# A change to a kernel

A Trainium2 kernel in raw Bass. Each change is traced through the code before it is run; then its result is given, and at the end why.

## The inputs

From the reference program:

~~~python
kernel_name = 'mk_flamingo_gated_d1_seqx_r4_9b02d5'
~~~

The reference program's inputs, by name, type and shape:

~~~text
x: float32 [1, 2048, 256]
ctx_1024: float32 [1, 1601, 256]
g_xattn: float32 [1]
g_ffn: float32 [1]
L0_xattn_ln_l_w: float32 [256]
L0_xattn_ln_l_b: float32 [256]
L0_xattn_ln_c_w: float32 [256]
L0_xattn_ln_c_b: float32 [256]
L0_xattn_Wq: float32 [256, 1024]
L0_xattn_Wkv: float32 [256, 2048]
L0_xattn_Wo: float32 [1024, 256]
L0_xattn_bo: float32 [256]
L0_ffn_w_gate: float32 [768, 256]
L0_ffn_w_up: float32 [768, 256]
L0_ffn_w_down: float32 [256, 768]
~~~

## The kernel

This version passes the check below. Parts that the changes do not touch are left out, as marked.

~~~python
from contextlib import ExitStack
import concourse.bass as bass
from concourse import mybir
ALU = mybir.AluOpType
ACT = mybir.ActivationFunctionType
AX_X = mybir.AxisListType.X
F32 = mybir.dt.float32
F32R = mybir.dt.float32r
I16 = mybir.dt.int16
I32 = mybir.dt.int32
U16T = mybir.dt.uint16
P = 128
N, S, DM = 2048, 1601, 256
# ... lines 14 to 16 left out
KT = DM // P
PAIRS = H // 2
NB = 512
NBS = N // NB
NT = N // P
# ... lines 22 to 27 left out
SB = -(-S // NB)
LN3 = ST + NT
SEGS = PAIRS * NBS
# ... lines 31 to 43 left out
EPS = 1e-5
# ... lines 45 to 48 left out
ROOT_MAGIC = 1597463007.0
NEWTON = 3
WMAX = 7.0
U16 = 65536.0
FT = FF // P
# ... lines 54 to 77 left out
        self.t0 = t0
# ... lines 79 to 82 left out
def ctx_at(t):
    return t if t < 4 else t + 4
def lat_at(t):
    return t + 4 if t < 4 else t + ST
# ... lines 87 to 107 left out
def segment_jobs(t):
    if t == 0:
        jobs = [(0, ("k", 0, 1)), (0, ("v", 0, 1)), (0, ("cT", 2, 0)), (0, ("cT", 2, 1)),
                (2, ("k", 0, 2)), (2, ("v", 0, 2)), (2, ("cT", 3, 0)), (2, ("cT", 3, 1)),
                (4, ("k", 0, 3)), (4, ("v", 0, 3)), (4, ("lT", 1, 0)), (4, ("lT", 1, 1)),
                (6, ("q", 1)), (6, ("lT", 2, 0)), (6, ("lT", 2, 1)), (6, ("k", 1, 0)),
                (8, ("v", 1, 0)), (8, ("lT", 3, 0)), (8, ("lT", 3, 1))]
# ... lines 115 to 119 left out
        jobs += [(0, ("q", t + 1))]
    for s in y_segments(t):
        jobs += [(0, ("y", s, 0)), (0, ("y", s, 1))]
    if turn_in(t) is not None:
        jobs += [(0, ("den", DENS[turn_in(t)][0]))]
    jobs += [(0, ("wT", m, j)) for m, j in WT_AT.get(t, [])]
    if t % 2 == 0:
# ... lines 127 to 134 stand in the diff
    return {key: n for n, key in enumerate(order)}
JOBS = job_table()
def bank_of(key):
    return JOBS[key] % 2
def place_of(key, seg):
    return JOBS[key] // 2
def attention_ffn(nc, x, ctx_rows, g_xattn, g_ffn, ln_l_w, ln_l_b, ln_c_w, ln_c_b,
                  Wq, Wkv, Wo, bo, w_gate, w_up, w_down, out):
# ... lines 143 to 145 left out
    with ExitStack() as ctx:
        def sb(name, shape, dt=F32, stack=ctx):
            return stack.enter_context(nc.sbuf_tensor(name, shape, dt))
        def sem(name):
            return ctx.enter_context(nc.semaphore(name))
        xacc = sb("xacc", [P, NT, DM])
        z = sb("z", [P, NT, DM])
        ident = sb("ident", [P, P])
        ones = sb("ones", [P, P])
        gates = sb("gates", [P, 2])
        tg = sb("tg", [P, 2])
        cols = sb("cols", [P, 4, KT])
        bo_t = sb("bo_t", [P, DM])
        pick = sb("pick", [P, 2])
        stats = sb("stats", [P, LN3 + NT, 6])
        mv = sb("mv", [P, LN3 + NT, 2])
# ... lines 162 to 168 left out
        wdT = sb("wdT", [P, 2, FT, DM], F32R)
# ... lines 170 to 173 left out
        with ExitStack() as att:
# ... lines 175 to 194 left out
            wo_raw = sb("wo_raw", [P, 2, DM], stack=att)
            wo_g = sb("wo_g", [P, 2, DM], stack=att)
# ... lines 197 to 200 left out
            cblocks = [e_flat[:, 4 * 2 * NB:5 * 2 * NB], acc[:, 1, :, :].rearrange("p h n -> p (h n)"),
                       acc[:, 2, :, :].rearrange("p h n -> p (h n)"), e_flat[:, 5 * 2 * NB:5 * 2 * NB + DM]]
            cblocks = [a.rearrange("p (t d) -> p t d", d=DM) for a in cblocks]
        with ExitStack() as ffn:
# ... lines 205 to 210 left out
            with ExitStack() as first:
                hT = sb("hT", [P, 2, KT, N], F32R, stack=first)
                up = sb("up", [P, FT, N], stack=first)
            ui = sb("ui", [P, FT, N], I16, stack=ffn)
            sb("pad2", [P, (2 * KT * N - FT * N // 2)], stack=ffn)
            ohl = sb("ohl", [P, 2, 2, FT, DM], F32R, stack=ffn)
            oi = sb("oi", [P, 2, FT, DM], I16, stack=ffn)
        zf = z[:, :, :].rearrange("p t d -> p (t d)")
        hi16 = zf[:, 0:N].bitcast(I16)
        sg = zf[:, 0:2 * FC].rearrange("p (a f n) -> p a f n", a=2, f=2)
        gi = zf[:, 2 * FC:3 * FC].bitcast(I16).rearrange("p (a f n) -> p a f n", a=2, f=2)
        su = zf[:, 3 * FC:4 * FC].bitcast(U16T).rearrange("p (a f n) -> p a f n", a=2, f=2)
        wpiece = [zf[:, FF * n:FF * n + FF] for n in range(5)] + [wdown1[:, :]]
        psum = nc.psum_tensor("ps", [P, 8, NB], F32)
        ps = ctx.enter_context(psum)
# ... lines 226 to 232 stand in the diff
        ctx_norm, lat_norm, lat_root, lat_pool = sem("ctx_norm"), sem("lat_norm"), sem("lat_root"), sem("lat_pool")
        w_inverse, w_scaled, w_round, w_quant = sem("w_inverse"), sem("w_scaled"), sem("w_round"), sem("w_quant")
        tanh_done, wo_scaled, bias_added, bias_scaled = sem("tanh_done"), sem("wo_scaled"), sem("bias_added"), sem("bias_scaled")
        in_wq, in_wkv = sem("in_wq"), sem("in_wkv")
        kvl_stored, klb_landed, vl_landed, wl_mult, wl_done = sem("kvl_stored"), sem("klb_landed"), sem("vl_landed"), sem("wl_mult"), sem("wl_done")
        el_exp, el_clip, el_stored, el_cols_landed = sem("el_exp"), sem("el_clip"), sem("el_stored"), sem("el_cols_landed")
        ebc_landed, el_spread_landed, den_whole, o_fixed, o_part = sem("ebc_landed"), sem("el_spread_landed"), sem("den_whole"), sem("o_fixed"), sem("o_part")
        job_ready = [sem("job_ready0"), sem("job_ready1")]
        job_taken = [sem("job_taken0"), sem("job_taken1")]
        w_high = sem("w_high")
        scores_ready, exp_done, clip_done, pv_done = sem("scores_ready"), sem("exp_done"), sem("clip_done"), sem("pv_done")
        summed = sem("summed")
        o_half, o_out = sem("o_half"), sem("o_out")
        den_landed, inv_done, inv_stored, inv_landed = sem("den_landed"), sem("inv_done"), sem("inv_stored"), sem("inv_landed")
        norm_done, heads_ready = sem("norm_done"), sem("heads_ready")
        y_last_ready, y_last_taken = sem("y_last_ready"), sem("y_last_taken")
        h_norm, h_root, h_top, hT_ready, h_int_a, h_int_v, h_high, h_low = sem("h_norm"), sem("h_root"), sem("h_top"), sem("hT_ready"), sem("h_int_a"), sem("h_int_v"), sem("h_high"), sem("h_low")
        col_ready, spread_ready = sem("col_ready"), sem("spread_ready")
        scale_done = sem("scale_done")
        f1_ready, f1_out = sem("f1_ready"), sem("f1_out")
        gi_scalar, peak_gi, peak_sig, peak_su = sem("gi_scalar"), sem("peak_gi"), sem("peak_sig"), sem("peak_su")
        gi_done, sig_done, su_done = sem("gi_done"), sem("sig_done"), sem("su_done")
        gs_done, gq_done, ui_done, ui_pool, o_done = sem("gs_done"), sem("gq_done"), sem("ui_done"), sem("ui_pool"), sem("o_done")
        oi_done, o_high, o_low = sem("oi_done"), sem("o_high"), sem("o_low")
        f2_ready, f2_out, stored = sem("f2_ready"), sem("f2_out"), sem("stored")
# ... lines 258 to 289 left out
            else:
                eng.wait_ge(ui_done, e - 1)
        @block.sync
        def _(sp):
            def load_ctx(b):
                sp.dma_start(cblocks[b],
                             ctx_rows[0, b * NB:(b + 1) * NB, :].rearrange("(t p) d -> p t d", p=P)).then_inc(in_ctx[b], 16)
# ... lines 297 to 309 stand in the diff
                                 w[:, bass.ds(P * p + at, P)].rearrange("(k q) n -> q k n", q=P)).then_inc(w_loaded[parity], 16)
# ... lines 311 to 316 stand in the diff
                load_x(b)
            load_pair(1, 1)
            sp.wait_ge(in_x[NBS - 1], 16)
            for k in range(KT):
                sp.dma_start(wkv_all[k], Wkv[P * k:P * k + P, :]).then_inc(in_wkv, 16)
            sp.dma_start(wq_all[:, :, :], Wq.rearrange("(k p) n -> p k n", k=KT)).then_inc(in_wq, 16)
            def turn_last_key_weights():
# ... lines 324 to 327 left out
                sp.dma_start(ebc[:, :, :].rearrange("p a n -> p (a n)"),
                             kvl_rows[0:2, :].rearrange("(o a) n -> o (a n)", o=1).to_broadcast([P, 2 * NB])).then_inc(klb_landed, 16)
                sp.dma_start(vl[:, :], kvl_rows[2:4, :].rearrange("a (q p) -> p (a q)", p=P),
                             allow_slow_non_contiguous=True).then_inc(vl_landed, 16)
            def store_last_key():
# ... lines 333 to 337 left out
                for h in range(2):
                    sp.dma_start(el_cols[:, h, :], el_rows[b, 2 * p + h, :].rearrange("(q p) -> p q", p=P),
                                 allow_slow_non_contiguous=True).then_inc(el_cols_landed, 16)
            def load_last_key(t, j):
                p, b = ORDER[t]
                sp.wait_ge(wl_mult, KT)
                for h in range(2):
                    sp.dma_start(ebc[DH * h:DH * h + DH, j, :],
                                 el_rows[b, 2 * p + h:2 * p + h + 1, :].to_broadcast([DH, NB])).then_inc(ebc_landed, 16)
            def load_ffn_weights():
                await_taken(sp, ("lT", NBS - 1, 1))
                for n, w in enumerate((w_gate, w_up)):
                    sp.dma_start(zf[:, n * FT * DM:(n + 1) * FT * DM].rearrange("p (t d) -> p t d", d=DM),
                                 w.rearrange("(t p) d -> p t d", p=P)).then_inc(in_w, 16)
                for n in range(KT):
                    sp.dma_start(wpiece[4 + n], w_down[P * n:P * n + P, :]).then_inc(in_w, 16)
            def turn_denominator(i):
# ... lines 355 to 374 left out
                for j in range(len(segs)):
                    for h in range(2):
                        sp.dma_start(rden[DH * h:DH * h + DH, j, :],
                                     inv_rows[2 * j + h:2 * j + h + 1, :].to_broadcast([DH, NB])).then_inc(inv_landed, 16)
# ... lines 379 to 396 left out
                    sp.dma_start(out[0, t * P:(t + w) * P, :].rearrange("(t p) d -> p t d", p=P),
                                 z[:, t:t + w, :]).then_inc(stored, 16)
            sp.wait_ge(stored, 16 * (GROUPS + 1))
        @block.gpsimd
        def _(pool):
            pool.memset(ident[:, :], 0.0).then_inc(ident_zero, 1)
            pool.wait_ge(ident_zero, 1)
# ... lines 404 to 410 stand in the diff
            for t in range(4, NT):
                n = lat_at(t)
                pool.tensor_scalar(z[:, t, :], xacc[:, t, :], lnt[:, 1, n:n + 1], lnt[:, 3, n:n + 1],
                                   ALU.mult, ALU.add).then_inc(lat_pool, 1)
            pool.wait_ge(lat_norm, 4)
            pool.wait_ge(lat_pool, NT - 4)
            def run(seg):
                t0 = seg.t0
                p, b = ORDER[t0]
                if b == 0:
# ... lines 421 to 423 left out
                    pool.tensor_tensor(wo_g[:, p % 2, :], wo_raw[:, p % 2, :], tg[:, 0:1].to_broadcast([P, DM]),
                                       ALU.mult).then_inc(wo_scaled, 1)
            segments(pool, run)
            for e in range(FCH):
                pool.wait_ge(sig_done, e + 1)
                if e >= 2:
                    pool.wait_ge(gs_done, e - 1)
                pool.tensor_scalar(su[:, e % 2, :, :], sg[:, e % 2, :, :], U16, 1.0, ALU.mult, ALU.mult).then_inc(su_done, 1)
                if e == 1:
                    pool.wait_ge(peak_sig, 1)
                    pool.tensor_scalar(peak_u[:, :], peak[:, 1:2], U16, 1.0, ALU.mult, ALU.mult).then_inc(peak_su, 1)
            pool.wait_ge(scale_done, 3)
            for e in range(2):
# ... lines 437 to 443 stand in the diff
                await_job(act, key)
                nc.scalar.activation(dst[:, k, key[1] * NB:key[1] * NB + w], ps_m[:, bank_of(key), 0:w], ACT.Identity,
                                     bias=cols[:, n + 1, k:k + 1], scale=cols[:, n, k:k + 1]).then_inc(job_taken[bank_of(key)], 1)
            def q_take(seg, t):
                key = ("q", t)
                await_job(act, key, seg)
                nc.scalar.copy(qb[:, t % 2, :], ps_m[:, bank_of(key), :]).then_inc(job_taken[bank_of(key)], 1)
            def k_take(seg, p, b):
                key, w = ("k", p, b), cols_of(b)
                await_job(act, key, seg)
                nc.scalar.copy(kb[p % 2][:, b * NB:b * NB + w], ps_m[:, bank_of(key), 0:w]).then_inc(job_taken[bank_of(key)], 1)
            def v_take(seg, p, b):
                key = ("v", p, b)
                await_job(act, key, seg)
                if b < SB - 1:
                    nc.scalar.copy(vb[:, p % 2, 4 * b:4 * b + 4, :],
                                   ps_m[:, bank_of(key), :].rearrange("p (t n) -> p t n", n=P)).then_inc(job_taken[bank_of(key)], 1)
                else:
                    nc.scalar.copy(vb[:, p % 2, FULL, :], ps_m[:, bank_of(key), 0:P]).then_inc(job_taken[bank_of(key)], 1)
            def ctx_take(b):
                for k in range(KT):
                    take_T(("cT", b, k), ctxT, 2, min(NB, CTXW - b * NB))
# ... lines 466 to 476 stand in the diff
                nc.scalar.copy(w_at(m, 0, j), ps_m[:, bank_of(key), :]).then_inc(w_high, 1)
            def den_take(seg, i):
                key = ("den", DENS[i][0])
                await_job(act, key, seg)
                if i:
                    act.wait_ge(den_landed, 16 * rows_turned(i))
# ... lines 483 to 512 left out
            def run(seg):
                t0 = seg.t0
                for st in range(steps_of(t0)):
# ... lines 516 to 525 left out
                    if t0 == 0:
                        if st == 0:
                            ctx_take(1)
                        if st in (2, 4, 6):
                            k_take(seg, 0, st // 2)
                            v_take(seg, 0, st // 2)
# ... lines 532 to 535 left out
                        if st == 8:
                            q_take(seg, 1)
                            lat_take(2)
                            k_take(seg, 1, 0)
                        if st == 10:
                            v_take(seg, 1, 0)
# ... lines 542 to 544 left out
                    if st == 2:
                        if t0 == 2:
                            el_take()
                        for p, b in kv_blocks(t0):
                            k_take(seg, p, b)
                            v_take(seg, p, b)
# ... lines 551 to 572 left out
            for j in range(KT * NBS):
                k, b = j % KT, j // KT
                if k == 0:
                    act.wait_ge(hT_ready, max(j, 6) + 1)
                    nc.scalar.activation(h_piece(j), ps[:, j, :], ACT.Copy, scale=fsc[:, 0, 2:3]).then_inc(h_int_a, 1)
                act.wait_ge((h_int_a, h_int_v)[k], b + 1)
                nc.scalar.copy(hT[:, 0, k, b * NB:(b + 1) * NB], h_piece(j)).then_inc(h_high, 1)
            half = FT * NBS
            def f1_take(c):
                m, f, b = f1_place(c)
                act.wait_ge(f1_ready, c + 1)
                nc.scalar.copy((gt, up)[m][:, f, b * NB:(b + 1) * NB], ps[:, c % 7, :]).then_inc(f1_out, 1)
            for c in range(half):
                f1_take(c)
            for e in range(FCH):
# ... lines 588 to 600 left out
                f1_take(half + 2 * e)
                f1_take(half + 2 * e + 1)
# ... lines 603 to 622 left out
        @block.vector
        def _(dve):
            chain = [0]
            def link(ins):
                chain[0] += 1
                ins.then_inc(dve_chain, 1)
                dve.wait_ge(dve_chain, chain[0])
# ... lines 630 to 636 stand in the diff
                    ins = dve.bn_aggr(mv[0:a.shape[0], at + n, :], stats[0:a.shape[0], at + n, :])
                link(ins)
            def inverse_root(*spans):
                for first, end, c1, c0 in spans:
# ... lines 641 to 648 stand in the diff
                    link(dve.scalar_tensor_tensor(out=y, in0=u, scalar=1.5, in1=y, op0=ALU.add, op1=ALU.mult))
            def normalise(at, src, dst, done):
                for n, (a, b) in enumerate(zip(src, dst)):
                    r = a.shape[0]
                    dve.tensor_scalar(b, a, mv[0:r, at + n, 0:1], lnt[0:r, 1, at + n:at + n + 1],
# ... lines 654 to 675 stand in the diff
                chain[0] += 1
                ins.then_inc(dve_chain, 1)
            def rows_of_block(b):
                return [xacc[:, t, :] for t in range(4 * b, 4 * b + 4)]
            def h_tops(b):
                dve.wait_ge(h_norm, 4 * b + 4)
                top(fst[:, 0, 2 * b:2 * b + 2],
                    z[:, 4 * b:4 * b + 4, :].rearrange("p (a t) d -> p a (t d)", a=2)).then_inc(h_top, 1)
            def norm_piece(t0, st, place):
                if (t0, st, place) in ((SEGS - 3, 4, 1), (SEGS - 2, 4, 1), (SEGS - 1, 3, 1)):
                    b = t0 - (SEGS - 3)
                    for half in range(2):
# ... lines 688 to 697 stand in the diff
            link(dve.memset(ones[:, :], 1.0))
            dve.memset(wl[:, :, H:QB], 0.0)
            dve.wait_ge(ident_done, 1)
            link(dve.tensor_tensor(pick[:, :], ident[:, 0:2 * QB:QB], ident[:, 2 * QB:4 * QB:QB], ALU.add))
            link(dve.memset(mv[:, ctx_at(ST - 1), :], 1.0))
# ... lines 703 to 721 stand in the diff
            def w_scales(n):
                w = PREP[n]
                blocks = wpiece[w].rearrange("p (n e) -> p n e", e=QB)
                dve.wait_ge(in_w, 64)
                link(top(wsc[:, w, 0, :], blocks))
                link(dve.tensor_scalar(wsc[:, w, 1, :], wsc[:, w, 0, :], 1.0 / WMAX, 1e-12, ALU.mult, ALU.max))
                dve.reciprocal(wsc[:, w, 2, :], wsc[:, w, 1, :]).then_inc(w_inverse, 1)
            def w_integers(n):
                w = PREP[n]
                dve.wait_ge(w_scaled, n + 1)
                dve.tensor_scalar(wpiece[w], wpiece[w], MAGIC, MAGIC, ALU.add, ALU.subtract).then_inc(w_round, 1)
# ... lines 733 to 737 left out
            def w_multiply(n, row, ready, done):
                w = PREP[n]
                blocks = wpiece[w].rearrange("p (n e) -> p n e", e=QB)
                dve.wait_ge(ready, n + 1)
                dve.tensor_tensor(blocks, blocks, wsc[:, w, row, :].unsqueeze(2).to_broadcast([P, WBLK, QB]),
                                  ALU.mult).then_inc(done, 1)
            def add_e(seg, st):
# ... lines 745 to 752 left out
                dve.tensor_tensor(acc[:, t0 % 3, :, :], a, e_buf[:, tiles_to(t0, st) % E_BUFS, :, :], ALU.add).then_inc(summed, 1)
            def by_rows(t, st):
                return t == SEGS - 1 and ROWS_AT <= st < ROWS_AT + 2
            def add_shared(t):
# ... lines 757 to 761 left out
                dve.tensor_tensor(a, a, e_buf[rows, tiles_to(even, FULL) % E_BUFS, :, :], ALU.add).then_inc(summed, 1)
            def w_last_key(k):
                dve.wait_ge(klb_landed, 16)
                dve.wait_ge(in_wq, 16)
                dve.tensor_tensor(wq_all[:, k, :], wq_all[:, k, :], ebc[:, :, :].rearrange("p a n -> p (a n)"), ALU.mult).then_inc(wl_mult, 1)
            def w_last_key_sum(k):
                dve.wait_ge(wl_mult, k + 1)
                dve.tensor_reduce(wl[:, k, 0:H], wq_all[:, k, :].rearrange("p (h d) -> p h d", d=DH), AX_X, ALU.add).then_inc(wl_done, 1)
# ... lines 770 to 772 left out
            def add_bias(b):
# ... lines 774 to 776 left out
                dve.tensor_tensor(rows, rows, bo_t[:, :].unsqueeze(1).to_broadcast([P, 4, DM]), ALU.add).then_inc(bias_added, 1)
            def invert_spread(i):
# ... lines 779 to 781 left out
                dve.tensor_tensor(den_spread[0:rows, :], den_spread[0:rows, :], el_spread[0:rows, :], ALU.add).then_inc(den_whole, 1)
                dve.wait_ge(den_whole, i + 1)
                dve.reciprocal(inv_spread[0:rows, :], den_spread[0:rows, :]).then_inc(inv_done, 1)
            def add_last_key(t, j):
# ... lines 786 to 789 left out
                dve.scalar_tensor_tensor(out=oT[:, t % 5, :], in0=ebc[:, j, :], scalar=vl[:, p:p + 1], in1=oT[:, t % 5, :],
                                         op0=ALU.mult, op1=ALU.add).then_inc(o_fixed, 1)
            def scale_out(seg, t):
# ... lines 793 to 795 left out
                dve.tensor_tensor(oT[:, t % 5, :], oT[:, t % 5, :], rden[:, DENS[i].index(t), :], ALU.mult).then_inc(norm_done, 1)
            def join_part(t):
# ... lines 798 to 802 left out
                dve.tensor_tensor(oT[:, t % 5, :], ps_o[:, 0, :], oT[:, t % 5, :], ALU.add).then_inc(o_part, 1)
            def join_out(t):
# ... lines 805 to 808 left out
                dve.tensor_tensor(oT[:, t % 5, :], ps_o[:, 1, :], oT[:, t % 5, :], ALU.add).then_inc(o_out, 1)
            def add_y(seg, t, half):
                key = ("y", t, half)
                n0 = 4 * ORDER[t][1] + 2 * half
# ... lines 813 to 816 left out
                dve.tensor_tensor(dst, ps_m[:, bank_of(key), :].rearrange("p (t d) -> p t d", d=DM), dst,
                                  ALU.add).then_inc(job_taken[bank_of(key)], 1)
            def run(seg):
                t0 = seg.t0
                for st in range(steps_of(t0)):
# ... lines 822 to 830 left out
                    elif st == 0 and t0 % 2:
                        add_shared(t0 - 1)
                    elif st == 0 and t0:
                        add_e(Seg(t0 - 1), FULL - 1)
                    elif st == 1 and t0:
# ... lines 836 to 862 left out
                    if st == 2 and PREP0 <= t0 < PREP0 + 3 * len(PREP):
# ... lines 864 to 866 left out
                        elif third == 1:
# ... lines 868 to 885 left out
            for half in range(2):
                dst = xacc[:, n + 2 * half:n + 2 * half + 2, :]
                dve.wait_ge(y_last_ready, half + 1)
                dve.tensor_tensor(dst, ps_s[:, half, :].rearrange("p (t d) -> p t d", d=DM), dst, ALU.add).then_inc(y_last_taken, 1)
# ... lines 890 to 893 left out
            for part in range(2):
                link(dve.tensor_tensor(el_cols[:, :, :], ps_m[:, den_bank, 2 * NBS * part:2 * NBS * part + 2 * NBS]
                                       .rearrange("p (q h) -> p h q", h=2), el_cols[:, :, :], ALU.add))
# ... lines 897 to 899 left out
            for half in range(2):
                dve.wait_ge(heads_ready, half + 1)
                for h in range(2):
                    for q in (2 * half, 2 * half + 1):
                        dve.wait_ge(y_last_taken, (2 if h == 0 else 2 + 4 * half + q % 2 + 1))
                        dve.scalar_tensor_tensor(out=xacc[:, n + q, :], in0=ps[:, 2 + 2 * h + half, DM * (q % 2):DM * (q % 2) + DM],
                                                 scalar=inv_last[:, h, q:q + 1], in1=xacc[:, n + q, :],
# ... lines 907 to 913 stand in the diff
            def scale_of(n, w, pieces, turn):
                top(fsc[:, n:n + w, 0], fst[:, n:n + w, 0:pieces]).then_inc(col_ready, 1)
                dve.wait_ge(spread_ready, turn + 1)
                real, most, raw = pre[:, n:n + w], fmax[:, n:n + w, 0], fmax[:, n:n + w, 1]
                scale, inverse = fsc[:, n:n + w, 1], fsc[:, n:n + w, 2]
                link(top(most, ps[:, 7, 0:P * w].rearrange("p (w q) -> p w q", q=P)))
                link(dve.scalar_tensor_tensor(out=raw, in0=most, scalar=1.0 / QMAX, in1=real, op0=ALU.mult, op1=ALU.mult))
                link(dve.tensor_scalar(scale, raw, 1e-12, None, ALU.max))
                link(dve.reciprocal(inverse, scale))
                dve.tensor_tensor(inverse, inverse, real, ALU.mult).then_inc(scale_done, 1)
# ... lines 924 to 927 left out
            link(dve.tensor_scalar(pre[:, 1:3], pre[:, 1:3], fsc[:, 0, 1:2], None, ALU.mult))
            def h_integers(j):
                dve.wait_ge(hT_ready, max(j, 6) + 1)
                dve.tensor_scalar(h_piece(j), ps[:, j, :], fsc[:, 0, 2:3], None, ALU.mult).then_inc(h_int_v, 1)
# ... lines 932 to 945 left out
            def gate_integers(e):
                if e >= GI_BUFS:
                    dve.wait_ge(gs_done, e + 1 - GI_BUFS)
                dve.tensor_scalar(gi_at(e), chunk(gt, e), fsc[:, 1, 2:3], None, ALU.mult).then_inc(gi_done, 1)
# ... lines 950 to 954 left out
            link(ins)
            scale_of(1, 1, pieces, 1)
            link(dve.tensor_scalar(pre[:, 3:4], fsc[:, 1, 1:2], 1.0 / U16, None, ALU.mult))
# ... lines 958 to 960 left out
            link(gate_peak(FCH - 1))
            link(dve.tensor_reduce(peak[:, 0:1], fst[:, 5, 0:pieces], AX_X, ALU.max))
            dve.tensor_scalar(peak_i[:, :], peak[:, 0:1], fsc[:, 1, 2:3], None, ALU.mult).then_inc(peak_gi, 1)
            for e in range(FCH):
                dve.wait_ge(su_done, e + 1)
                dve.tensor_tensor_reduce(chunk(gt, e), gi_at(e), su[:, e % 2, :, :], -1.0, 0.0, ALU.mult, ALU.max,
# ... lines 967 to 969 left out
                if e == 2:
                    dve.wait_ge(peak_gi, 1)
                    dve.wait_ge(peak_su, 1)
                    dve.tensor_tensor(fst[:, 3, FCH:FCH + 1], peak_i[:, :], peak_u[:, :], ALU.mult)
                ins = f1_top(1, e)
            dve.wait_ge(gs_done, FCH)
            link(ins)
            scale_of(2, 2, pieces, 2)
            link(dve.tensor_tensor(pre[:, 4:5], fsc[:, 3, 1:2], fsc[:, 2, 1:2], ALU.mult))
            for e in range(FCH):
                dve.wait_ge(gq_done, e + 1)
                await_ui(dve, e)
                dve.tensor_tensor(chunk(gt, e), gi_at(e), chunk(ui, e), ALU.mult).then_inc(o_done, 1)
# ... lines 983 to 986 left out
            link(top(fst[:, 4, pieces - 2:pieces], chunk(gt, FCH - 1)))
            scale_of(4, 1, pieces, 3)
            link(dve.scalar_tensor_tensor(out=fsc[:, 4, 3:4], in0=fsc[:, 4, 1:2], scalar=-1.0, in1=tg[:, 1:2],
                                          op0=ALU.mult, op1=ALU.mult))
            def out_integers(g, r0=0, r1=DM):
# ... lines 992 to 994 left out
                dve.tensor_scalar(oi[:, g % 2, :, r0:r1], gt[:, :, DM * g + r0:DM * g + r1], fsc[:, 4, 2:3], None,
                                  ALU.mult).then_inc(oi_done, 1)
# ... lines 997 to 1001 left out
            def result(g):
                dve.wait_ge(f2_ready, g + 1)
                dve.scalar_tensor_tensor(out=z[:, 2 * g:2 * g + 2, :], in0=ps[:, g % 4, :].rearrange("p (t d) -> p t d", d=DM),
                                         scalar=fsc[:, 4, 3:4], in1=xacc[:, 2 * g:2 * g + 2, :],
                                         op0=ALU.mult, op1=ALU.add).then_inc(f2_out, 1)
            def last_result(m):
                g = GROUPS - 1
                dve.wait_ge(f2_ready, g + 1 + m)
                dve.scalar_tensor_tensor(out=z[:, 2 * g + m, :], in0=ps[:, (g + m) % 4, 0:DM], scalar=fsc[:, 4, 3:4],
                                         in1=xacc[:, 2 * g + m, :], op0=ALU.mult, op1=ALU.add).then_inc(f2_out, 1)
# ... lines 1012 to 1023 left out
        def _(pe):
# ... lines 1025 to 1029 left out
            def transposes(key, tiles, apart=P):
                bank = bank_free(key)
                for i, (r, src) in enumerate(tiles):
                    ins = pe.transpose(bank[:, apart * i:apart * i + r], src, ident[0:r, 0:r])
                ins.then_inc(job_ready[bank_of(key)], 1)
            def q_job(seg, t, at):
# ... lines 1036 to 1038 left out
                if t < NBS:
                    await_all_taken(pe, [("lT", b, k) for k in range(KT)])
# ... lines 1041 to 1043 left out
            def k_job(seg, p, b, at):
                key, w = ("k", p, b), cols_of(b)
                bank = bank_free(key, seg)
                pe.wait_ge(w_loaded[at[0]], at[1])
                if p == 0:
                    await_all_taken(pe, [("cT", b, k) for k in range(KT)])
                for k in range(KT):
                    ins = pe.matmul(bank[:, 0:w], wst[:, at[0], 1, k, :], ctxT[:, k, b * NB:b * NB + w], start=(k == 0), stop=(k == KT - 1))
                ins.then_inc(job_ready[bank_of(key)], 1)
            def v_job(seg, p, b, at):
                key = ("v", p, b)
                bank = bank_free(key, seg)
                for i, st in enumerate(range(4 * b, min(4 * b + 4, ST))):
                    for k in range(KT):
                        ins = pe.matmul(bank[:, P * i:P * i + P], ctxT[:, k, P * st:P * st + P], wst[:, at[0], 2, k, :],
                                        start=(k == 0), stop=(k == KT - 1))
                ins.then_inc(job_ready[bank_of(key)], 1)
# ... lines 1061 to 1088 left out
            def y_job(seg, t, half):
                key = ("y", t, half)
# ... lines 1091 to 1095 left out
                for m in range(2):
                    n0 = P * (2 * half + m)
                    ins = pe.matmul(bank[:, DM * m:DM * m + DM], oT[:, t % 5, n0:n0 + P], wo_g[:, p % 2, :], start=True, stop=True)
                ins.then_inc(job_ready[bank_of(key)], 1)
            def y_last(t, half):
                pe.wait_ge(norm_done, SEGS - 1)
                pe.wait_ge(exp_done, tiles_to(SEGS))
                for m in range(2):
                    n0 = P * (2 * half + m)
                    ins = pe.matmul(ps_s[:, half, DM * m:DM * m + DM], oT[:, t % 5, n0:n0 + P], wo_g[:, ORDER[t][0] % 2, :],
                                    start=True, stop=True)
                ins.then_inc(y_last_ready, 1)
            def y_heads(t, half):
                pe.wait_ge(o_out, SEGS)
                for m in range(2):
                    n0 = P * (2 * half + m)
                    for h in range(2):
                        rows = slice(DH * h, DH * h + DH)
                        ins = pe.matmul(ps[:, 2 + 2 * h + half, DM * m:DM * m + DM], oT[rows, t % 5, n0:n0 + P],
                                        wo_g[rows, ORDER[t][0] % 2, :], start=True, stop=True)
                ins.then_inc(heads_ready, 1)
            def loaded(p, seg):
                v = 64 * (p // 2 + 1)
                return p % 2, v
            def kvl_job():
# ... lines 1121 to 1123 left out
                for k in range(KT):
                    for n in range(4):
                        ins = pe.matmul(bank[QB * n:QB * n + QB, :], ctxT[:, k, CTXW - 1:CTXW].to_broadcast([P, QB]),
                                        wkv_all[k][:, NB * n:NB * n + NB], start=(k == 0), stop=(k == KT - 1))
                ins.then_inc(job_ready[bank_of(key)], 1)
            def el_job():
# ... lines 1130 to 1132 left out
                await_all_taken(pe, [("lT", b, k) for b in range(NBS) for k in range(KT)])
# ... lines 1134 to 1138 left out
            def scores(seg, st):
                t0 = seg.t0
                g, (p, b) = tiles_to(t0, st), ORDER[t0]
                if st == 0:
                    keys = [("k", p, b) for b in range(SB)] if b == 0 and t0 else []
# ... lines 1144 to 1148 left out
                if st == FULL:
                    await_all_taken(pe, [("k", ORDER[t0 + 1][0], SB - 1), ("q", t0 + 1)])
                for half in range(2):
                    t = t0 + half if st == FULL else t0
                    key0 = P * st if st == FULL else P * st + HALF * half
                    for h in range(2):
                        rows = slice(DH * h, DH * h + DH)
                        ins = pe.matmul(sc[HALF * half:HALF * half + HALF, g % 2, h, :], kb[ORDER[t][0] % 2][rows, key0:key0 + HALF],
                                        qb[rows, t % 2, :], start=True, stop=True)
                ins.then_inc(scores_ready, 1)
            def values(seg, st):
# ... lines 1160 to 1166 left out
                for half in range(2):
                    rows = slice(HALF * half, HALF * half + HALF)
                    for h in range(2):
                        ins = pe.matmul(ps_o[DH * h:DH * h + DH, half, :], vb[rows, p % 2, st, DH * h:DH * h + DH],
                                        e_buf[rows, g % E_BUFS, h, :], start=(st == 0),
                                        stop=(st == FULL - 1 and (half == 1 or t0 % 2 == 1)))
                ins.then_inc(pv_done, 1)
            def shared_values(t):
# ... lines 1175 to 1177 left out
                await_taken(pe, ("v", pairs[1], SB - 1))
# ... lines 1179 to 1190 left out
            def ctx_transpose(b, k):
                tiles = range(4 * b, min(4 * b + 4, ST))
                pe.wait_ge(ctx_norm, tiles[-1] + 1)
                if b < SB - 1:
                    transposes(("cT", b, k), [(P, cblocks[b][:, t % 4, P * k:P * k + P]) for t in tiles])
                else:
                    transposes(("cT", b, k), [(r, cblocks[b][0:r, 0, P * k:P * k + P]) for r in (HALF, SLAST)], HALF)
            def lat_transpose(b, k):
                if b == 0:
                    pe.wait_ge(lat_norm, 4)
# ... lines 1201 to 1213 stand in the diff
                ctx_transpose(1, k)
            def w_transposes(key):
                _, m, j = key
                pe.wait_ge(w_quant, 2 * TURNED.index(m) + 2)
                tiles = []
                for n in range(4 * j, 4 * j + 4):
                    if m < 2:
                        k, f = n // FT, n % FT
                        at = DM * (FT * m + f) + P * k
# ... lines 1223 to 1227 left out
            def run(seg):
                t0 = seg.t0
                steps = steps_of(t0)
                for st in range(steps):
                    if st + 2 < steps:
                        scores(seg, st + 2)
                    elif t0 + 1 < SEGS:
# ... lines 1235 to 1238 left out
                    for key in [k for at, k in segment_jobs(t0) if at == st]:
# ... lines 1240 to 1242 left out
                        elif kind == "q":
                            q_job(seg, t0 + 1, loaded(ORDER[t0 + 1][0], seg))
                        elif kind == "k":
                            k_job(seg, key[1], key[2], loaded(key[1], seg))
                        elif kind == "v":
                            v_job(seg, key[1], key[2], loaded(key[1], seg))
                        elif kind == "y":
                            y_job(seg, key[1], key[2])
                        elif kind == "cT":
                            ctx_transpose(key[1], key[2])
                        elif kind == "lT":
                            lat_transpose(key[1], key[2])
                        elif kind == "kvl":
                            kvl_job()
                        elif kind == "el":
# ... lines 1258 to 1264 left out
            end = Seg(SEGS)
            def keep_clock(bank, n):
                for _ in range(n):
                    pe.matmul(ps[:, bank, NB - P:NB], ident[:, :], ident[:, :], start=True, stop=True)
# ... lines 1269 to 1275 left out
            def spread_max(n, w, turn):
# ... lines 1277 to 1279 left out
                for j in range(w):
                    ins = pe.matmul(ps[:, 7, P * j:P * j + P], fsc[:, n + j, 0:1].to_broadcast([P, P]), ident[:, :],
                                    start=True, stop=True)
                ins.then_inc(spread_ready, 1)
            def split(out_ap, lhs, rhs, first, last):
                for n, (i, j) in enumerate(((0, 0), (0, 1), (1, 0))):
                    ins = pe.matmul(out_ap, lhs(i), rhs(j), start=(first and n == 0), stop=(last and n == 2))
                return ins
            pe.wait_ge(y_last_taken, 2 + 2 * NBS)
            for j in range(KT * NBS):
# ... lines 1290 to 1297 left out
                for i in range(4):
                    ins = pe.transpose(ps[:, j, P * i:P * i + P], z[:, 4 * b + i, P * k:P * k + P], ident[:, :])
# ... lines 1300 to 1302 left out
            half = FT * NBS
            for c in range(2 * half):
# ... lines 1305 to 1311 left out
                for k in range(KT):
                    ins = split(ps[:, c % 7, :], lambda i: wgu[:, m, i, k, P * f:P * f + P],
                                lambda j: hT[:, j, k, b * NB:(b + 1) * NB], k == 0, k == KT - 1)
                ins.then_inc(f1_ready, 1)
                if c == half + 1:
# ... lines 1317 to 1324 left out
            def down(out_ap, g, m, i, weights, first, last):
                for f in range(FT):
                    for n, j in enumerate(weights):
                        ins = pe.matmul(out_ap, ohl[:, g % 2, i, f, P * m:P * m + P], wdT[:, j, f, :],
                                        start=(first and f == 0 and n == 0), stop=(last and f == FT - 1 and n == len(weights) - 1))
                return ins
            for g in range(GROUPS):
                bank = [ps[:, g % 4, DM * m:DM * m + DM] for m in range(2)]
# ... lines 1333 to 1344 left out
                if g == GROUPS - 1:
                    bank[1] = ps[:, (g + 1) % 4, 0:DM]
# ... lines 1347 to 1356 left out
def kernel(**inputs):
# ... lines 1358 to 1367 left out
    args.append(nc.dram_tensor("out_0_dram", (1, N, DM), F32, kind="ExternalOutput").ap())
# ... lines 1369 to 1371 left out
~~~

## The check

Each version is built for the chip and then run in the instruction-level simulator with its race detector on. The run must end, and the outputs must be finite and agree with the reference within bounds. A version can fail by a data race, a semaphore race, a deadlock, NaN or inf, wrong values, a read of memory that it has not written, or a refusal by the build. The simulator fills memory that was never written with NaN and refuses most reads of bytes that still belong to an earlier tile. The race detector takes semaphore waits and drains, with what follows from them, as order. Queue order serves between TensorE's matmuls and transposes, except in the row-tile case below; on another engine it does not order a compute instruction's write after an earlier compute instruction's read, whatever the distance. It also counts as data races, when nothing orders them, two engines on one PSUM bank and 32-partition quadrant, reads included; two matmuls from different row tiles of one tiling mode into one bank and quadrant; and two Pool instructions in which different Q7 cores both read or both write the same 16 partitions, the cores being counted from each operand's start partition. A wait on an engine's compute instruction covers its earlier compute instructions. Most reads of SBUF or PSUM bytes last written under another tensor's name are refused, padding included.

## Change 1, to the kernel above

~~~diff
--- before.py
+++ after.py
@@ -127,8 +127,8 @@
         jobs += [(FULL, ("m", t + 1))]
     return jobs
 def job_table():
-    order = [("cT", 0, k) for k in range(KT)] + [("lT", 0, k) for k in range(KT)]
-    order += [("k", 0, 0), ("q", 0), ("v", 0, 0)] + [("cT", 1, k) for k in range(KT)]
+    order = [("cT", 0, k) for k in range(KT)] + [("k", 0, 0)] + [("lT", 0, k) for k in range(KT)]
+    order += [("v", 0, 0), ("q", 0)] + [("cT", 1, k) for k in range(KT)]
     for t in range(SEGS):
         order += [key for _, key in segment_jobs(t)]
     order += [("rows",), ("den", SEGS - 1)]
@@ -226,7 +226,8 @@
         ps_s, ps_o, ps_m = ps[:, 0:4, :], ps[:, 4:6, :], ps[:, 6:8, :]
         sc = ps_s.rearrange("p (a h) n -> p a h n", h=2)
         in_ctx, in_x = [sem(f"in_ctx{b}") for b in range(SB)], [sem(f"in_x{b}") for b in range(NBS)]
-        in_small, in_w = sem("in_small"), sem("in_w")
+        in_ctx_late = sem("in_ctx_late")
+        in_cols, in_gates, in_bias, in_w = sem("in_cols"), sem("in_gates"), sem("in_bias"), sem("in_w")
         w_loaded = [sem("w_loaded0"), sem("w_loaded1")]
         ident_zero, ident_done = sem("ident_zero"), sem("ident_done")
         dve_chain = sem("dve_chain")
@@ -297,13 +298,14 @@
             def load_x(b):
                 sp.dma_start(xacc[:, 4 * b:4 * b + 4, :],
                              x[0, b * NB:(b + 1) * NB, :].rearrange("(t p) d -> p t d", p=P)).then_inc(in_x[b], 16)
-            load_ctx(0)
+            for half in range(2):
+                sp.dma_start(cblocks[0][:, 2 * half:2 * half + 2, :],
+                             ctx_rows[0, DM * half:DM * half + DM, :].rearrange("(t p) d -> p t d", p=P)).then_inc((in_ctx[0], in_ctx_late)[half], 16)
             load_x(0)
             for n, a in enumerate((ln_l_w, ln_l_b, ln_c_w, ln_c_b)):
-                sp.dma_start(cols[:, n, :], a.rearrange("(k p) -> p k", k=KT), allow_slow_non_contiguous=True).then_inc(in_small, 16)
+                sp.dma_start(cols[:, n, :], a.rearrange("(k p) -> p k", k=KT), allow_slow_non_contiguous=True).then_inc(in_cols, 16)
             for n, a in enumerate((g_xattn, g_ffn)):
-                sp.dma_start(gates[:, n:n + 1], a.rearrange("(a n) -> a n", a=1).to_broadcast([P, 1])).then_inc(in_small, 16)
-            sp.dma_start(bo_t[:, :], bo.rearrange("(a n) -> a n", a=1).to_broadcast([P, DM])).then_inc(in_small, 16)
+                sp.dma_start(gates[:, n:n + 1], a.rearrange("(a n) -> a n", a=1).to_broadcast([P, 1])).then_inc(in_gates, 16)
             def load_pair(p, parity):
                 for n, (w, at) in enumerate(((Wq, 0), (Wkv, 0), (Wkv, H * DH))):
                     sp.dma_start(wst[:, parity, n, :, :],
@@ -311,6 +313,7 @@
                 sp.dma_start(wo_raw[:, parity, :], Wo[bass.ds(P * p, P), :]).then_inc(w_loaded[parity], 16)
             load_pair(0, 0)
             load_ctx(1)
+            sp.dma_start(bo_t[:, :], bo.rearrange("(a n) -> a n", a=1).to_broadcast([P, DM])).then_inc(in_bias, 16)
             load_ctx(2)
             sp.dma_start(cblocks[SB - 1][0:SLAST, 0, :], ctx_rows[0, (ST - 1) * P:S, :]).then_inc(in_ctx[SB - 1], 16)
             for b in range(1, NBS):
@@ -404,7 +407,8 @@
             pool.affine_select(out=ident[:, :], in_=ident[:, :], compare_op=ALU.not_equal, fill=1.0, base=0,
                                pattern=[[-1, P]], channel_multiplier=1).then_inc(ident_done, 1)
             pool.wait_ge(tanh_done, 1)
-            pool.wait_ge(in_small, 16 * 7)
+            pool.wait_ge(in_bias, 16)
+            pool.wait_ge(lat_norm, 4)
             pool.tensor_scalar(bo_t[:, :], bo_t[:, :], tg[:, 0:1], None, ALU.mult).then_inc(bias_scaled, 1)
             pool.wait_ge(bias_scaled, 1)
             pool.wait_ge(lat_root, 1)
@@ -437,7 +441,7 @@
                 pool.tensor_scalar(chunk(ui, e), chunk(up, e), fsc[:, 2, 2:3], 1.0, ALU.mult, ALU.mult).then_inc(ui_pool, 1)
         @block.scalar
         def _(act):
-            act.wait_ge(in_small, 16 * 7)
+            act.wait_ge(in_gates, 32)
             nc.scalar.activation(tg[:, :], gates[:, :], ACT.Tanh).then_inc(tanh_done, 1)
             def take_T(key, dst, n, w):
                 k = key[2]
@@ -466,11 +470,12 @@
             def lat_take(b):
                 for k in range(KT):
                     take_T(("lT", b, k), latT, 0, NB)
+            act.wait_ge(in_cols, 64)
             ctx_take(0)
+            k_take(None, 0, 0)
             lat_take(0)
-            k_take(None, 0, 0)
+            v_take(None, 0, 0)
             q_take(None, 0)
-            v_take(None, 0, 0)
             def w_take(m, j):
                 key = ("wT", m, j)
                 await_job(act, key)
@@ -630,7 +635,7 @@
             def moments(at, src, ready=None):
                 for n, a in enumerate(src):
                     if ready and n in ready:
-                        dve.wait_ge(ready[n], 16)
+                        dve.wait_ge(*ready[n])
                     ins = dve.bn_stats(stats[0:a.shape[0], at + n, :], a)
                 link(ins)
                 for n, a in enumerate(src):
@@ -641,8 +646,7 @@
                     ins = dve.tensor_scalar(lnt[:, 0, first:end], mv[:, first:end, 1], c1, c0, ALU.mult, ALU.add)
                 link(ins)
                 a, y, u = (lnt[:, j, spans[0][0]:spans[-1][1]] for j in range(3))
-                link(dve.tensor_scalar(y.bitcast(I32), a.bitcast(I32), 1, None, ALU.logical_shift_right))
-                link(dve.tensor_scalar(y.bitcast(I32), y.bitcast(I32), -1.0, ROOT_MAGIC, ALU.mult, ALU.add))
+                link(dve.tensor_scalar(y.bitcast(I32), a.bitcast(I32), -0.5, ROOT_MAGIC, ALU.mult, ALU.add))
                 for _ in range(NEWTON):
                     link(dve.tensor_tensor(u, y, y, ALU.mult))
                     link(dve.scalar_tensor_tensor(out=u, in0=u, scalar=-0.5, in1=a, op0=ALU.mult, op1=ALU.mult))
@@ -654,22 +658,20 @@
                                       ALU.subtract, ALU.mult).then_inc(done, 1)
             def top(dst, src):
                 return dve.tensor_reduce(dst, src, AX_X, ALU.max, apply_absolute_value=True)
-            def root_step(first, end, k):
+            def root_step(first, end, k, c1=1.0, c0=EPS):
                 dve.wait_ge(dve_chain, chain[0])
                 a, y, u, m = (lnt[:, j, first:end] for j in range(4))
                 if k == 0:
-                    ins = dve.tensor_scalar(a, mv[:, first:end, 1], 1.0, EPS, ALU.mult, ALU.add)
+                    ins = dve.tensor_scalar(a, mv[:, first:end, 1], c1, c0, ALU.mult, ALU.add)
                 elif k == 1:
-                    ins = dve.tensor_scalar(y.bitcast(I32), a.bitcast(I32), 1, None, ALU.logical_shift_right)
-                elif k == 2:
-                    ins = dve.tensor_scalar(y.bitcast(I32), y.bitcast(I32), -1.0, ROOT_MAGIC, ALU.mult, ALU.add)
-                elif k == 3 + 3 * NEWTON:
+                    ins = dve.tensor_scalar(y.bitcast(I32), a.bitcast(I32), -0.5, ROOT_MAGIC, ALU.mult, ALU.add)
+                elif k == 2 + 3 * NEWTON:
                     dve.scalar_tensor_tensor(out=m, in0=mv[:, first:end, 0], scalar=-1.0, in1=y,
                                              op0=ALU.mult, op1=ALU.mult).then_inc(h_root, 1)
                     return
+                elif k % 3 == 2:
+                    ins = dve.tensor_tensor(u, y, y, ALU.mult)
                 elif k % 3 == 0:
-                    ins = dve.tensor_tensor(u, y, y, ALU.mult)
-                elif k % 3 == 1:
                     ins = dve.scalar_tensor_tensor(out=u, in0=u, scalar=-0.5, in1=a, op0=ALU.mult, op1=ALU.mult)
                 else:
                     ins = dve.scalar_tensor_tensor(out=y, in0=u, scalar=1.5, in1=y, op0=ALU.add, op1=ALU.mult)
@@ -688,10 +690,10 @@
                         await_taken(dve, ("y", t0 - 2, half))
                     moments(LN3 + 4 * b, rows_of_block(b))
                 k = 2 * (st - 5) + place
-                if t0 == SEGS - 2 and 0 <= k <= 3 + 3 * NEWTON:
+                if t0 == SEGS - 2 and 0 <= k <= 2 + 3 * NEWTON:
                     root_step(LN3, LN3 + 2 * NBS, k)
                 k += 2
-                if t0 == SEGS - 1 and 0 <= k <= 3 + 3 * NEWTON:
+                if t0 == SEGS - 1 and 0 <= k <= 2 + 3 * NEWTON:
                     root_step(LN3 + 2 * NBS, LN3 + 3 * NBS, k)
                 if t0 == SEGS - 1 and place == 1 and st in (1, 2):
                     h_tops(st - 1)
@@ -703,19 +705,34 @@
             crows = [cblocks[t // 4][0:rows_of(t), t % 4, :] for t in range(ST)]
             lrows = [xacc[:, t, :] for t in range(NT)]
             twice = (1.0 + EPS, EPS * EPS)
-            moments(ctx_at(0), crows[0:4] + lrows[0:4], {0: in_ctx[0], 4: in_x[0]})
-            inverse_root((ctx_at(0), lat_at(0), 1.0, EPS), (lat_at(0), ctx_at(4), *twice))
-            normalise(ctx_at(0), crows[0:4], crows[0:4], ctx_norm)
+            moments(ctx_at(0), crows[0:4], {0: (in_ctx[0], 16), 2: (in_ctx_late, 16)})
+            for k in range(2 + 3 * NEWTON):
+                root_step(ctx_at(0), lat_at(0), k)
+                if k == 1:
+                    dve.wait_ge(in_x[0], 16)
+                if 1 <= k < 5:
+                    dve.bn_stats(stats[:, lat_at(k - 1), :], lrows[k - 1])
+                if 5 <= k < 9:
+                    dve.bn_aggr(mv[:, lat_at(k - 5), :], stats[:, lat_at(k - 5), :])
+            dve.wait_ge(dve_chain, chain[0])
+            for k in range(2 + 3 * NEWTON):
+                if k < 4:
+                    normalise(ctx_at(k), crows[k:k + 1], crows[k:k + 1], ctx_norm)
+                root_step(lat_at(0), ctx_at(4), k, *twice)
+            dve.wait_ge(dve_chain, chain[0])
             normalise(lat_at(0), lrows[0:4], [z[:, t, :] for t in range(4)], lat_norm)
-            moments(ctx_at(4), crows[4:], {4 * b: in_ctx[b + 1] for b in range(SB - 1)})
-            inverse_root((ctx_at(4), lat_at(4), 1.0, EPS))
-            normalise(ctx_at(4), crows[4:12], crows[4:12], ctx_norm)
+            moments(ctx_at(4), crows[4:8], {0: (in_ctx[1], 16)})
+            inverse_root((ctx_at(4), ctx_at(8), 1.0, EPS))
+            normalise(ctx_at(4), crows[4:8], crows[4:8], ctx_norm)
+            moments(ctx_at(8), crows[8:], {0: (in_ctx[2], 16), 4: (in_ctx[3], 16)})
+            inverse_root((ctx_at(8), lat_at(4), 1.0, EPS))
+            normalise(ctx_at(8), crows[8:12], crows[8:12], ctx_norm)
             def first_norms(st):
                 if st == 0:
                     normalise(ctx_at(12), crows[12:], crows[12:], ctx_norm)
-                    moments(lat_at(4), lrows[4:8], {0: in_x[1]})
+                    moments(lat_at(4), lrows[4:8], {0: (in_x[1], 16)})
                 if st == 1:
-                    moments(lat_at(8), lrows[8:], {0: in_x[2], 4: in_x[3]})
+                    moments(lat_at(8), lrows[8:], {0: (in_x[2], 16), 4: (in_x[3], 16)})
                     inverse_root((lat_at(4), LN3, *twice))
                     dve.scalar_tensor_tensor(out=lnt[:, 3, lat_at(4):LN3], in0=mv[:, lat_at(4):LN3, 0], scalar=-1.0,
                                              in1=lnt[:, 1, lat_at(4):LN3], op0=ALU.mult, op1=ALU.mult).then_inc(lat_root, 1)
@@ -907,7 +924,7 @@
                                                  op0=ALU.mult, op1=ALU.add).then_inc(y_last_taken, 1)
             dve.wait_ge(y_last_taken, 2 + 2 * NBS)
             moments(at, [xacc[:, t, :] for t in range(n, NT)])
-            for k in range(4 + 3 * NEWTON):
+            for k in range(3 + 3 * NEWTON):
                 root_step(at, at + NBS, k)
             normalise(at + 2, [xacc[:, n + 2, :], xacc[:, n + 3, :]], [z[:, n + 2, :], z[:, n + 3, :]], h_norm)
             h_tops(NBS - 1)
@@ -1201,13 +1218,26 @@
                 else:
                     pe.wait_ge(lat_pool, 4 * b)
                 transposes(("lT", b, k), [(P, z[:, 4 * b + i, P * k:P * k + P]) for i in range(4)])
+            def warm_up(n):
+                for _ in range(n):
+                    pe.matmul(ps[:, 0, 0:P], ident[:, :], ident[:, :], start=True, stop=True)
+            warm_up(8)
+            for landed in (in_ctx[0], in_ctx_late):
+                pe.wait_ge(landed, 16)
+                warm_up(2)
+            for links in range(6, 6 + 2 + 3 * NEWTON):
+                pe.wait_ge(dve_chain, links)
+                warm_up(1)
+            for t in range(3):
+                pe.wait_ge(ctx_norm, t + 1)
+                warm_up(1)
             for k in range(KT):
                 ctx_transpose(0, k)
+            k_job(None, 0, 0, loaded(0, None))
             for k in range(KT):
                 lat_transpose(0, k)
-            k_job(None, 0, 0, loaded(0, None))
+            v_job(None, 0, 0, loaded(0, None))
             q_job(None, 0, loaded(0, None))
-            v_job(None, 0, 0, loaded(0, None))
             scores(Seg(0), 0)
             scores(Seg(0), 1)
             for k in range(KT):
~~~

### Trace

1. Hunks in order.
   - `job_table`: places 0 to 8 are reordered.
   - Semaphores: `in_small` becomes `in_cols`, `in_gates` and `in_bias`; `in_ctx_late` is new.
   - SP: block 0 of the context is loaded in two halves, and the `bo_t` load moves after `load_ctx(1)`.
   - Pool: it waits on `in_bias` and `lat_norm`.
   - ACT: it waits on `in_gates` 32, then `in_cols` 64; the take order changes.
   - DVE: `moments` takes tuples, the root seed becomes one instruction, `root_step` has one step fewer, and the first norms are interleaved and split.
   - The last hunk adds `warm_up` on PSUM bank 0, new PE waits and a new job order.

2. Job table. The new places are cT00=0, cT01=1, k00=2, lT00=3, lT01=4, v00=5, q0=6, cT10=7, cT11=8. There are still nine, so later places keep their banks. PE issues cT, cT, `k_job`, lT, lT, `v_job`, `q_job`, then cT1. ACT takes `ctx_take(0)`, `k_take`, `lat_take(0)`, `v_take`, `q_take`. Per bank the takes are 0,2,4,6 on bank 0 and 1,3,5 on bank 1, the same on both sides, so every count matches its job.

3. Does a moved job lose an operand wait? `k_job` with p=0 awaits both cT(0,k) and `w_loaded` at 64. `v_job` has no printed wait for either, but `k_job` still precedes it on PE. `q_job` awaits lT when `t < NBS`. k00 and q0 now share bank 0's `job_taken`, and q0's count of 4 includes k00's count of 2. The start lines of `scores` are partly left out; under the new places, a wait for q0 also covers k00.

4. DMA semaphores. Four `cols` loads give 64 and two `gates` loads give 32; each total is awaited whole. `in_bias` has one load. The Trainium skill's DMA page says that intermediate values do not tell which bytes landed, and no wait here uses one. The halves cover rows 0–255 into tiles 0–1 and 256–511 into tiles 2–3 of `cblocks[0]`. `moments` waits `{0: (in_ctx[0], 16), 2: (in_ctx_late, 16)}`, so each tile has its own landed half.

5. ACT. Tanh reads `gates` alone, after 32. `cols` is first read in `take_T`, after `act.wait_ge(in_cols, 64)`. Pool reads `tg` after `tanh_done` and `bo_t` after `in_bias`. Could its extra `lat_norm` wait make a cycle? DVE needs only `ident_done` from Pool before its fourth `lat_norm`, and that increment comes earlier on Pool. No cycle forms.

6. Chain count before the roots. The links are `ones` 1, `pick` 2, `mv` memset 3, bn_stats 4, bn_aggr 5. The first `root_step` loop has k = 0 to 10 and raises 6 to 16. PE's `range(6, 6 + 2 + 3 * NEWTON)` is 6 to 16. Every value is reached, and each increment is issued behind a wait on the previous one, so no wait can be met out of order.

7. First loop on columns 0–3 (`lat_at(0)` is 4). k=2 makes u=y², k=3 the half product, k=4 the new y; k=5–7 and 8–10 repeat. So k=10 writes the third y, and the `h_root` branch at k=11 is not entered.

8. Are the interleaved unlinked statistics ordered? bn_stats 0–3 follow the root steps at k=1–4; `in_x[0]` is awaited at k=1. The aggregation at k=5 reads stats 0, issued before root step 2. Root step 5 has waited for step 4's increment, which covers it. At k=8, stats 3 was issued after step 4 and is covered because step 8 waited for step 7. The aggregation at k=8 is likewise before steps 9 and 10, and the bare chain wait on 16 covers it before `mv` is read for columns 4–7. The DVE read-after-write warning is met by these semaphores.

9. Second loop. Context tile k is normalised with y in columns 0–3, already awaited, while roots run on columns 4–7 with `twice`. The operands are disjoint. The in-place write of `crows[k]` follows bn_stats behind the chain. The closing wait precedes the latent normalise into `z`.

10. Later splits. Context tiles 4–7 use columns 8–11. `crows[8:]` uses columns 12–16: `{0: in_ctx[2], 4: in_ctx[3]}` puts tile 12 at index 4, and `lat_at(4)` is 17, the right end. Its 65 rows leave other partitions at the memset 1.0. `ctx_norm` rises 4, 8, 12, then 13 in `first_norms`. All printed `ready` users now pass tuples.

11. Seed. `a*-0.5 + ROOT_MAGIC` on int32 operands replaces shift and subtract. The skill's VectorE page says that integers are converted to fp32 and are exact only below 2^24, so the bits near 1e9 round by tens of units. That is a tiny relative error in a seed, and the old second step had the same rounding. Three Newton steps remove it. Mult and add are arithmetic together; no bit operation is mixed in.

12. `root_step` users. The end loop runs `3 + 3 * NEWTON` = 12 trips, k=0–11, including the `h_root` step. The interleaved calls allow k up to 11. One step fewer ends earlier, and the `h_root` count is unchanged.

13. `warm_up` writes bank 0, columns 0–127, from the full array; nobody reads bank 0 until scores, whose `start=True` matmuls overwrite it in TensorE order. Job banks are 6 and 7. The full 128-row warm-up is not another row tile of the scores' mode. The `ctx_norm` waits 1–3 are met by DVE's in-order normalises.

14. Does the first `warm_up(8)` read `ident` before Pool has filled it? No wait on `ident_done` is printed on PE; earlier, `ctx_norm` covered it through DVE. Lines 1025–1029, at the head of the PE body, are left out and may hold that wait. The printed lines do not establish either case, so this stays the open risk: if the wait is absent, it is a data race at the start.

15. Weighing: job order, banks, counts, statistics and seed all close. No printed line shows a definite fault. The riskiest new access is `warm_up` reading `ident`, whose ordering rests on left-out PE lines; among printed accesses it is bn_aggr at k=5–8, closed by `dve.wait_ge(dve_chain, chain[0])` in `root_step`. A pass is forecast, with a data race as the alternative.

Verdict before the run: it passes the check (chance of passing: 74 in 100).

### Result

The version passed the check. It also gave the right result on a Trainium2 chip.

## Why change 1 passed

A near version failed with a semaphore race:

~~~text
SemaphoreRace: DVE (I-2839) waits for semaphore $100 in_ctx0 >= 16, which can be met by SP (I-52) (incremented it to 16) and also by SP (I-53) (incremented it to 32): on hardware the wait may pass after either.
~~~

From that version to this one:

~~~diff
--- before.py
+++ after.py
@@ -227,4 +227,5 @@
         sc = ps_s.rearrange("p (a h) n -> p a h n", h=2)
         in_ctx, in_x = [sem(f"in_ctx{b}") for b in range(SB)], [sem(f"in_x{b}") for b in range(NBS)]
+        in_ctx_late = sem("in_ctx_late")
         in_cols, in_gates, in_bias, in_w = sem("in_cols"), sem("in_gates"), sem("in_bias"), sem("in_w")
         w_loaded = [sem("w_loaded0"), sem("w_loaded1")]
@@ -300,5 +301,5 @@
             for half in range(2):
                 sp.dma_start(cblocks[0][:, 2 * half:2 * half + 2, :],
-                             ctx_rows[0, DM * half:DM * half + DM, :].rearrange("(t p) d -> p t d", p=P)).then_inc(in_ctx[0], 16)
+                             ctx_rows[0, DM * half:DM * half + DM, :].rearrange("(t p) d -> p t d", p=P)).then_inc((in_ctx[0], in_ctx_late)[half], 16)
             load_x(0)
             for n, a in enumerate((ln_l_w, ln_l_b, ln_c_w, ln_c_b)):
@@ -705,5 +706,5 @@
             lrows = [xacc[:, t, :] for t in range(NT)]
             twice = (1.0 + EPS, EPS * EPS)
-            moments(ctx_at(0), crows[0:4], {0: (in_ctx[0], 16), 2: (in_ctx[0], 32)})
+            moments(ctx_at(0), crows[0:4], {0: (in_ctx[0], 16), 2: (in_ctx_late, 16)})
             for k in range(2 + 3 * NEWTON):
                 root_step(ctx_at(0), lat_at(0), k)
@@ -1222,6 +1223,6 @@
                     pe.matmul(ps[:, 0, 0:P], ident[:, :], ident[:, :], start=True, stop=True)
             warm_up(8)
-            for done in range(2):
-                pe.wait_ge(in_ctx[0], 16 * (done + 1))
+            for landed in (in_ctx[0], in_ctx_late):
+                pe.wait_ge(landed, 16)
                 warm_up(2)
             for links in range(6, 6 + 2 + 3 * NEWTON):
~~~

The riskiest place is the split load of context block 0. Two DMAs in flight now fill `cblocks[0]`, and DVE and PE each wait for the first half alone before the second. This version gives each half its own semaphore: `.then_inc((in_ctx[0], in_ctx_late)[half], 16)`. The waits `{0: (in_ctx[0], 16), 2: (in_ctx_late, 16)}` and PE's `for landed in (in_ctx[0], in_ctx_late)` can therefore each be met by one DMA only.

In the near version both halves raised `in_ctx[0]`, and DVE waited for 16 and then 32. The message names that pair: the wait for `in_ctx0 >= 16` can be met by SP (I-52) or by SP (I-53). The rule comes from the message, and the Trainium skill's DMA page gives the chip's reason: engine completions of a second DMA can fill the count before the first has fully landed, so each in-flight slot needs its own semaphore. Stale rows in tiles 0 and 1 would be the likely harm on a chip; not run.

The merged waits elsewhere stay sound because all increments are awaited: `in_gates` 32 from two loads and `in_cols` 64 from four.

The trace in hindsight. The forecast was right. Step 4 decided it: each half has its own semaphore, and every shared total is awaited whole. Recounted, the chain values 6 to 16, the nine job places and the twelve end-loop trips hold.

Step 8 holds as well: the k=1 statistic follows `root_step` k=1 and precedes step 2, as the step says.

Step 14 rested on left-out lines at the head of PE. The pass settles for the checker that `ident` is ordered before `warm_up(8)`; which line does it is not printed. Step 3 also leaned on partly left-out `scores` lines.

To carry over. When one load is split into several DMAs and a consumer waits for the first part alone, check that each part in flight has its own semaphore; a shared one is sound where the full total is awaited, or where each increment that the wait does not count is ordered after the wait or after the increments that it counts.
